# Causal attention, then two layers of windowed attention and gated feed-forward

A Trainium2 kernel in Tile, and a series of changes to it. Each change is traced through the code, then its result is given.

The kernel first runs 16-head causal attention over four sequences of 1024 rows, leaving normalised rows in `y_sb` and the sum before the norm in `x_keep`. Two layers of local attention then walk 64 windows of 128 rows; a three-slot `ring` holds each window's turned queries and keys beside the turned probabilities of an earlier window. Most windows are turned by `stage`, with DVE transposes into `turned` and sixteen DMAs into `ring`; the `fast` windows at both ends use `turn` and `turn_e` on PE. The feed-forward steps of each group of four windows are laid out by `F_PLAN` and `f_start` and run from three `feed` places per iteration. The loop stands under `tc.manual_schedule(`, so the listed engines follow the code's order, and Tile adds the waits for data and slots.

## The inputs

The reference program's inputs, by name, type and shape:

~~~text
L0_attn_x: float32 [4, 1024, 256]
L0_attn_wq: float32 [256, 256]
L0_attn_bq: float32 [256]
L0_attn_wk: float32 [256, 256]
L0_attn_bk: float32 [256]
L0_attn_wv: float32 [256, 256]
L0_attn_bv: float32 [256]
L0_attn_wo: float32 [256, 256]
L0_attn_bo: float32 [256]
L0_ffn_wqkv: float32 [2, 256, 1536]
L0_ffn_q_scale: float32 [2, 64]
L0_ffn_k_scale: float32 [2, 64]
L0_ffn_wo: float32 [2, 512, 256]
L0_ffn_ln_g: float32 [2, 256]
L0_ffn_ln_b: float32 [2, 256]
L0_ffn_w1: float32 [2, 256, 1364]
L0_ffn_b1: float32 [2, 1364]
L0_ffn_w2: float32 [2, 682, 256]
L0_ffn_b2: float32 [2, 256]
~~~

## The kernel

This version passes the check below. Parts that the changes do not touch are left out, as marked.

~~~python
from contextlib import ExitStack
import numpy as np
import concourse.bass as bass
import concourse.tile as tile
from concourse import mybir
from concourse._compat import with_exitstack
from concourse.masks import make_identity
F32 = mybir.dt.float32
AF = mybir.ActivationFunctionType
ALU = mybir.AluOpType
AX = mybir.AxisListType
PSUM = bass.MemoryType.PSUM
P = 128
B, T, D = 4, 1024, 256
NW = T // P
NT = B * NW
EPS = 1e-5
NEG = -1.0e30
H, HD, STRIP = 16, 16, 32
NC4 = H // 4
ONE = HD
VW = HD + 1
ASCALE = 0.25
DEPTH, LH, LD = 2, 8, 64
INNER = LH * LD
HID = 682
NF = 6
REST = HID - (NF - 1) * P
N1 = 2 * NF - 1
HALF = D // 2
GRP = 4
SEGQ, SEGK, NSEG = 2 * LH, 2 * LH + 4, 2 * LH + 8
FAST = (4, 2)
NCOL = 4 + DEPTH * (4 + N1)
# ... lines 35 to 52 left out
):
    nc = tc.nc
    const = ctx.enter_context(tc.tile_pool(name="const", bufs=1))
    y_sb = const.tile([P, NT, D], F32, name="y_sb")
    keep = ctx.enter_context(tc.tile_pool(name="keep", bufs=1, space=bass.MemoryType.DRAM))
    x_keep = keep.tile([B, P, NW, D], F32, name="x_keep")
    la = ctx.enter_context(tc.tile_pool(name="la", bufs=1))
    actx = ExitStack()
    xpool = actx.enter_context(tc.tile_pool(name="xpool", bufs=2))
    xs = {}
    def load_x(b, t0, t1):
        if t0 == 0:
            xs[b] = xpool.tile([P, NW, D], F32, tag="x", name=f"x_{b}")
        nc.sync.dma_start(
            xs[b][:, t0:t1, :], x[b, t0 * P : t1 * P, :].rearrange("(t p) d -> p t d", p=P),
        )
# ... lines 69 to 71 left out
    def load_attn(l):
        wqkv_sb = la.tile([P, 2, 3 * INNER], F32, tag="wqkv", name=f"wqkv_{l}")
        nc.sync.dma_start(wqkv_sb, wqkv[l].rearrange("(c p) n -> p c n", p=P))
        layer.setdefault(l, {}).update(wqkv=wqkv_sb)
    def load_tab(l, i):
        if i == 0:
            sc_sb = la.tile([P, 1, 4 * LD], F32, tag="sc", name=f"sc_{l}")
            nc.sync.dma_start(sc_sb, scales[l : l + 1].partition_broadcast(P))
            layer.setdefault(l, {}).update(sc=sc_sb)
        tab = la.tile([P, GRP, 4 * LD], F32, tag=f"tab{i}", name=f"tab{i}_{l}")
        rows = rope[i * GRP * P : (i + 1) * GRP * P, :]
        nc.sync.dma_start(tab, rows.rearrange("(w p) n -> p w n", p=P))
        layer[l]["flat", i] = tab
        layer[l]["tab", i] = tab.rearrange("p w (a s d) -> p w a s d", a=2, s=2)
    def scale_tab(l, i):
        tab = layer[l]["flat", i]
        nc.gpsimd.tensor_tensor(
            tab, tab, layer[l]["sc"].to_broadcast([P, GRP, 4 * LD]), ALU.mult
        )
    def load_out(l):
        wlo_sb = la.tile([P, NC4, D], F32, tag="wlo", name=f"wlo_{l}")
        nc.sync.dma_start(wlo_sb, wlo[l].rearrange("(c p) n -> p c n", p=P))
        layer[l].update(wlo=wlo_sb)
    cols_sb = const.tile([P, NCOL], F32, name="cols_sb")
    rows_sb = const.tile([P, DEPTH, D], F32, name="rows_sb")
    ident = const.tile([P, P], F32, name="ident")
    make_identity(nc, ident)
    mhalf = const.tile([P, 16], F32, name="mhalf")
    nc.gpsimd.memset(mhalf, -0.5)
    zero = const.tile([P, 1], F32, name="zero")
    nc.gpsimd.memset(zero, 0.0)
    def masked(m, pattern, mult):
        nc.gpsimd.memset(m, 0.0)
        nc.gpsimd.affine_select(
            out=m, in_=m, compare_op=ALU.is_ge, fill=NEG, base=0, pattern=[[pattern, P]],
            channel_multiplier=mult,
        )
    mask_w = const.tile([P, 3 * P], F32, name="mask_w")
    masked(mask_w[:, 0:P], 1, -1)
    masked(mask_w[:, P : 2 * P], -1, 1)
    masked(mask_w[:, 2 * P :], 1, -1)
    def rstd(pool, var, n, name):
        ve = pool.tile([P, NW], F32, tag="ve", name=f"ve_{name}")
        nc.vector.tensor_scalar_add(ve[:, 0:n], var, EPS)
        rs = pool.tile([P, NW], F32, tag="rs", name=f"rs_{name}")
        nc.gpsimd.tensor_tensor(rs[:, 0:n], ve[:, 0:n], mhalf[:, 0:n], ALU.pow)
        return rs
    with actx:
        aw = actx.enter_context(tc.tile_pool(name="aw", bufs=1))
        a1 = actx.enter_context(tc.tile_pool(name="a1", bufs=1))
        a2 = actx.enter_context(tc.tile_pool(name="a2", bufs=2))
        a3 = actx.enter_context(tc.tile_pool(name="a3", bufs=3))
        a5 = actx.enter_context(tc.tile_pool(name="a5", bufs=5))
        a8 = actx.enter_context(tc.tile_pool(name="a8", bufs=6))
        pat = actx.enter_context(tc.tile_pool(name="pat", bufs=3, space=PSUM))
        pas = actx.enter_context(tc.tile_pool(name="pas", bufs=3, space=PSUM))
        pa1 = actx.enter_context(tc.tile_pool(name="pa1", bufs=2, space=PSUM))
        def one(name):
            return pa1.tile([P, 512], F32, tag="one", name=name)
        mask_c = aw.tile([P, 512], F32, name="mask_c")
        nc.gpsimd.memset(mask_c, 0.0)
        masked(mask_c[:, 384:512], -1, 1)
        wq_sb = aw.tile([P, 2, D], F32, name="wq_sb")
        wk_sb = aw.tile([P, 2, D], F32, name="wk_sb")
        wv_sb = aw.tile([P, 2, D], F32, name="wv_sb")
        wo_sb = aw.tile([P, 2, D], F32, name="wo_sb")
# ... lines 138 to 141 left out
        rows_c = aw.tile([P, 2, D], F32, name="rows_c")
        nc.sync.dma_start(rows_c, rows[0:2].partition_broadcast(P))
        nc.sync.dma_start(rows_sb, rows[2:].partition_broadcast(P))
        nc.sync.dma_start(wo_sb, wo.rearrange("(c p) n -> p c n", p=P))
        v_sb = []
        for i in range(2):
            v_sb.append(aw.tile([P, NW, H * VW + HD], F32, name=f"v_sb{i}"))
        qbuf = [aw.tile([P, T], F32, name=f"qbuf{i}") for i in range(3)]
        kbuf = [aw.tile([P, T], F32, name=f"kbuf{i}") for i in range(4)]
        nmax = []
        for i in range(NW):
            m = aw.tile([P, 4, STRIP], F32, name=f"nmax{i}")
# ... lines 154 to 168 left out
        NCH = B * NC4
        UNITS_T = [(0, kt) for kt in range(4)] + [(1, kt) for kt in range(8)]
        UNITS_M = (
# ... lines 172 to 174 left out
        NU = 12
        WARM = 26
        LAG = 2
        stats, xnTs, qTms, dense, avs_, mxs = {}, {}, {}, {}, {}, {}
        qTs, kTs = (lambda n: qbuf[n % 3]), (lambda n: kbuf[n % 4])
        def norm(b, t0=0, t1=NW):
            if t0 == 0:
                xnTs[b] = a1.tile([P, 2, T], F32, tag="xnT", name=f"xnT_{b}")
            mv = a5.tile([P, NW, 2], F32, tag="mv", name=f"mv_{b}_{t0}")
            for t in range(t0, t1):
                st = a2.tile([P, 6], F32, tag="st", name=f"st_{b}_{t}")
                nc.vector.bn_stats(st, xs[b][:, t, :])
                nc.vector.bn_aggr(mv[:, t, :], st)
            rs = rstd(a5, mv[:, t0:t1, 1], t1 - t0, f"a{b}_{t0}")
            for t in range(t0, t1):
                stats[b, "t", t] = (mv[:, t, 0:1], rs[:, t - t0 : t - t0 + 1])
        def prep_x(b, t2):
            for t in (2 * t2, 2 * t2 + 1):
                xn = a3.tile([P, D], F32, tag="xn", name=f"xn_{b}_{t}")
                mean, rs = stats.pop((b, "t", t))
                nc.vector.tensor_scalar(xn, xs[b][:, t, :], mean, rs, ALU.subtract, ALU.mult)
                stats[b, "xn", t] = xn
        def prep_a(b, t2):
            pt = one(f"pxn_{b}_{t2}")
            for i in range(2):
                xn = stats.pop((b, "xn", 2 * t2 + i))
                for c in range(2):
                    o = c * 256 + i * P
                    nc.tensor.transpose(pt[:, o : o + P], xn[:, c * P : (c + 1) * P], ident)
            nc.scalar.copy(
                xnTs[b][:, :, t2 * 256 : (t2 + 1) * 256], pt.rearrange("p (c n) -> p c n", c=2)
            )
        def prep_b(b, t2):
# ... lines 208 to 214 left out
                    )
            for i in range(2):
                nc.vector.tensor_tensor(
                    v_sb[b % 2][:, 2 * t2 + i, 0 : H * VW].rearrange("p (h s) -> p h s", s=VW)[
                        :, :, 0:HD
                    ],
                    pv[:, i * D : (i + 1) * D].rearrange("p (h d) -> p h d", h=H),
                    rows_c[:, 0, :].rearrange("p (h d) -> p h d", h=H),
                    ALU.add,
                )
            xb = xs[b][:, 2 * t2 : 2 * t2 + 2, :]
            nc.gpsimd.tensor_tensor(
                xb, xb, rows_c[:, 1:2, :].to_broadcast([P, 2, D]), ALU.add
            )
        def project(b, d, which, h):
            if h == 0:
                dense[b, d, which] = a1.tile(
                    [P, T], F32, tag=f"dense{which}", name=f"dense{which}_{b}_{d}"
                )
            dst, wt = dense[b, d, which], (wq_sb, wk_sb)[which]
            pp = one(f"pp_{b}_{d}_{which}_{h}")
            ts = slice(h * 256, (h + 1) * 256)
            for k in range(2):
                nc.tensor.matmul(
                    pp[:, 0:256], lhsT=wt[:, k, d * P : (d + 1) * P], rhs=xnTs[b][:, k, ts],
                    start=(k == 0), stop=(k == 1),
                )
            nc.scalar.activation(
                dst[:, ts], pp[:, 0:256], AF.Identity,
                bias=cols_sb[:, which * 2 + d : which * 2 + d + 1],
            )
        def spread(n, h, kq=nc.sync):
            b, c = divmod(n, NC4)
            ts = slice(h * 512, (h + 1) * 512)
            for which, dst in enumerate((qTs(n), kTs(n))):
                for j in range(4):
                    r = (c % 2) * 64 + j * HD
                    (kq if which else nc.sync).dma_start(
                        dst[STRIP * j : STRIP * j + HD, ts],
                        dense[b, c // 2, which][r : r + HD, ts],
                    )
        def pair(n, u, pr):
            first, final = n < 0, n + 1 == NCH
            if (first or final) and pr:
                return
            th = () if first else range(4) if final else (2 * pr, 2 * pr + 1)
            sh = () if final else range(4) if first else (2 - 2 * pr, 3 - 2 * pr)
            def bank(pool, h):
                p, tag = ((pat, "t"), (pas, "s"))[pool]
                return p.tile([P, 512], F32, tag=tag, name=f"{'ts'[pool]}_{n}_{u}_{h}")
            todo = []
            if th:
                qb, kt = UNITS_T[u]
                c0 = max(0, kt * P - qb * 512)
                ts = {h: bank(final and h % 2, h) for h in th}
                for j, h in enumerate(th):
                    r = slice(32 * h, 32 * h + 32)
                    todo.append((j, 0, ts[h][:, c0:512], kTs(n)[r, kt * P : (kt + 1) * P],
                                 qTms[n][r, qb * 512 + c0 : (qb + 1) * 512]))
            if sh:
                i, piece = UNITS_M[u]
                k0 = piece * 512
                k1 = min(k0 + 512, (i + 1) * P)
                w = k1 - k0
                diag = k1 == (i + 1) * P and piece == i // 4
                ss = {h: bank(not (first and h % 2), h) for h in sh}
                for j, h in enumerate(sh):
                    r = slice(32 * h, 32 * h + 32)
                    todo.append((j, 1, ss[h][:, 0:w], qTs(n + 1)[r, i * P : (i + 1) * P],
                                 kTs(n + 1)[r, k0:k1]))
            for j, _, o, lhsT, rhs in sorted(todo, key=lambda x: x[:2]):
                nc.tensor.matmul(o, lhsT=lhsT, rhs=rhs, start=True, stop=True)
            if sh:
                if i >= 4 and piece == 0 and pr == 0:
                    mxs[n + 1, i] = a5.tile([P, 4, 2], F32, tag="mx", name=f"mx_{n + 1}_{i}")
                for h in sh:
# ... lines 291 to 294 left out
                    if diag:
                        junk = a2.tile([P, 512], F32, tag="junk", name=f"junk_{n}_{u}_{h}")
                        nc.vector.tensor_tensor_reduce(
                            out=junk[:, 0:w], in0=ss[h][:, 0:w], in1=mask_c[:, 512 - w : 512],
                            scale=1.0, scalar=-3.0e38, op0=ALU.add, op1=ALU.max, accum_out=acc,
                        )
                    else:
                        nc.vector.tensor_reduce(acc, ss[h][:, 0:w], AX.X, ALU.max)
                if piece and (pr or first):
                    nc.vector.tensor_reduce(
                        nmax[i][:, :, ONE], mxs.pop((n + 1, i)), AX.X, ALU.max
                    )
            for h in th:
                if h % 2 == 0:
                    et = a8.tile([P, 2, 512], F32, tag="et", name=f"et_{n}_{u}_{h}")
                nc.scalar.activation(et[:, h % 2, c0:512], ts[h][:, c0:512], AF.Exp, scale=ASCALE)
                if h % 2 == 0:
                    continue
# ... lines 313 to 321 left out
        def put_maxima(n, qb):
            if qb == 0:
                qTms[n] = a2.tile([P, T], F32, tag="qTm", name=f"qTm_{n}")
            pm = one(f"pm_{n}_{qb}")
            for i in range(4):
                nc.tensor.transpose(
                    pm[:, i * P : (i + 1) * P],
                    nmax[4 * qb + i].rearrange("p j s -> p (j s)"), ident,
                )
            qs = slice(qb * 512, (qb + 1) * 512)
            nc.vector.tensor_tensor(qTms[n][:, qs], qTs(n)[:, qs], pm, ALU.subtract)
        def products(n, u):
# ... lines 334 to 346 left out
            if kt == 4 * qb + 3:
                avs = a2.tile([P, 512], F32, tag="avs", name=f"avs_{n}_{qb}")
                nc.scalar.copy(avs, av)
                avs_[n, "out", qb] = avs
        def put_out(n, qb):
# ... lines 352 to 357 left out
            rec = a2.tile([P, 4, 4, 1], F32, tag="rec", name=f"rec_{n}_{qb}")
            nc.vector.reciprocal(rec, po4[:, :, :, ONE : ONE + 1])
            t0 = b * NW + 4 * qb
            nc.vector.tensor_tensor(
                y_sb[:, t0 : t0 + 4, c * 64 : (c + 1) * 64].rearrange(
                    "p t (j d) -> p t j d", j=4
                ),
                po4[:, :, :, 0:HD], rec.to_broadcast([P, 4, 4, HD]), ALU.mult,
            )
        oTs = {}
        def out_a(b, t2):
            pt = one(f"pot_{b}_{t2}")
            for i in range(2):
                for c in range(2):
                    o = (2 * i + c) * P
                    nc.tensor.transpose(
                        pt[:, o : o + P], y_sb[:, b * NW + 2 * t2 + i, c * P : (c + 1) * P], ident
                    )
            oTs[b, t2] = a2.tile([P, 2, 2, P], F32, tag="oT", name=f"oT_{b}_{t2}")
            nc.scalar.copy(oTs[b, t2].rearrange("p i c n -> p (i c n)"), pt)
        def out_b(b, t2):
# ... lines 379 to 387 left out
            xt = xs[b][:, t0 : t0 + 2, :]
            nc.vector.tensor_tensor(xt, pr.rearrange("p (i d) -> p i d", i=2), xt, ALU.add)
            mv = a2.tile([P, 2, 2], F32, tag="mvo", name=f"mvo_{b}_{t2}")
            for i in range(2):
                st = a2.tile([P, 6], F32, tag="sto", name=f"sto_{b}_{t2}_{i}")
# ... lines 393 to 396 left out
        def out_c(b, t2):
            mv, rs = stats.pop((b, t2))
            for i in range(2):
                t = 2 * t2 + i
                nc.vector.tensor_scalar(
                    y_sb[:, b * NW + t, :], xs[b][:, t, :], mv[:, i, 0:1], rs[:, i : i + 1],
                    ALU.subtract, ALU.mult,
                )
            if t2 == 3:
                nc.sync.dma_start(x_keep[b], xs.pop(b))
                if b + 2 < B:
                    load_x(b + 2, 0, NW)
# ... lines 409 to 411 left out
            def put(u, fn, *a):
                f[u].append((fn, a))
            def spreads(u, h):
                put(u, spread, n + 2, h)
                put(u, spread, n + 3, h)
            def outs(ob, t2, u):
                put(u, out_a, ob, t2)
                put(u + 1, out_b, ob, t2)
                if u + 2 < NU:
                    put(u + 2, out_c, ob, t2)
            def quarters(pb, d, first, *slots):
                for i, u in enumerate(slots):
                    put(u, project, pb, d, (first + i) % 2, (first + i) // 2)
# ... lines 425 to 469 left out
        ):
# ... lines 471 to 491 left out
            for n in range(-1, NCH):
# ... lines 493 to 503 left out
                if n == 1:
                    load_attn(0)
                    load_tab(0, 0)
                    load_tab(0, 1)
                    load_out(0)
                if n == 3:
                    scale_tab(0, 0)
# ... lines 511 to 528 left out
    lw = ctx.enter_context(tc.tile_pool(name="lw", bufs=1))
    f1 = ctx.enter_context(tc.tile_pool(name="f1", bufs=1))
    f2 = ctx.enter_context(tc.tile_pool(name="f2", bufs=2))
    f3 = ctx.enter_context(tc.tile_pool(name="f3", bufs=3))
    f4 = ctx.enter_context(tc.tile_pool(name="f4", bufs=4))
    f5 = ctx.enter_context(tc.tile_pool(name="f5", bufs=5))
    ps = ctx.enter_context(tc.tile_pool(name="ps", bufs=8, space=PSUM))
    def one(name):
        return ps.tile([P, 512], F32, tag="one", name=name)
    NG = NW // GRP
# ... lines 539 to 543 left out
    N = len(wins)
    state, ffn = {}, {}
    ring_sb = f1.tile([P, 3 * NSEG * P + 2 * 4 * P], F32, name="ring_sb")
    ring = ring_sb[:, 0 : 3 * NSEG * P].rearrange("p (s k n) -> p s k n", s=3, k=NSEG)
    edges = ring_sb[:, 3 * NSEG * P :].rearrange("p (b k n) -> p b k n", b=2, k=4)
    turned = f1.tile([P, NSEG, 4, 32], F32, name="turned")
    nc.gpsimd.memset(turned, 0.0)
    def fast(n):
        return n < FAST[0] or n >= N - FAST[1]
    def load_ffn(l):
        w1_sb = lw.tile([P, 2, N1 * P], F32, tag="w1", name=f"w1_{l}")
        nc.sync.dma_start(w1_sb, w1[l].rearrange("(c p) n -> p c n", p=P))
        c0 = 4 + l * (4 + N1)
        layer[l].update(
            w1=w1_sb, lg=cols_sb[:, c0 : c0 + 2], lb=cols_sb[:, c0 + 2 : c0 + 4],
            b1=cols_sb[:, c0 + 4 : c0 + 4 + N1],
        )
    def load_ffn2(l):
        w2_sb = lw.tile([P, NF, D], F32, tag="w2", name=f"w2_{l}")
        nc.sync.dma_start(w2_sb, w2[l].rearrange("(c p) n -> p c n", p=P))
        layer[l].update(w2=w2_sb)
    def ytile(n):
        _, b, _, w = wins[n]
        return b * NW + w
    def transposed(n):
        G, b, l, w = wins[n]
# ... lines 570 to 573 left out
        hT = f2.tile([P, 2, P + 1], F32, tag="hT", name=f"hT_{n}")
# ... lines 575 to 577 left out
        else:
            nc.scalar.copy(hT[:, 1, 0:1], state[b, "edge"])
        edge = f4.tile([P, 1], F32, tag="edge", name=f"edge_{n}")
        nc.scalar.copy(edge, hT[:, 1, P : P + 1])
        state[b, "edge"] = edge
        state[n, "hT"] = hT
    def qkv(n):
        G, b, l, w = wins[n]
        hT = state.pop((n, "hT"))
        lhs = (hT[:, 0, 1 : P + 1], hT[:, 1, 0:P])
        wt, tab5 = layer[l]["wqkv"], layer[l]["tab", w // GRP]
        pq = [one(f"p{x}_{n}") for x in "qkv"]
        for i in range(3):
            for c in range(2):
                nc.tensor.matmul(
                    pq[i], lhsT=lhs[c], rhs=wt[:, c, i * INNER : (i + 1) * INNER],
                    start=(c == 0), stop=(c == 1),
                )
        m2 = f1.tile([P, 2, INNER], F32, tag="m2", name=f"m2_{n}")
        rot = f2.tile([P, 2, INNER], F32, tag="rot", name=f"rot_{n}")
        m3 = f1.tile([P, 2, INNER], F32, tag="m3", name=f"m3_{n}")
        hd = LD // 2
        for a in range(2):
            nc.scalar.activation(m2[:, a, :], pq[a], AF.Square)
            q3 = pq[a].rearrange("p (h d) -> p h d", h=LH)
            nc.vector.tensor_tensor(
                rot[:, a, :].rearrange("p (h d) -> p h d", h=LH), q3,
                tab5[:, w % GRP, a, 0:1, :].to_broadcast([P, LH, LD]), ALU.mult,
            )
            m33 = m3[:, a, :].rearrange("p (h d) -> p h d", h=LH)
            for lo, hi in ((0, hd), (hd, 0)):
                nc.vector.tensor_tensor(
                    m33[:, :, lo : lo + hd], q3[:, :, hi : hi + hd],
                    tab5[:, w % GRP, a, 1:2, lo : lo + hd].to_broadcast([P, LH, hd]), ALU.mult,
                )
        last = w % GRP == GRP - 1
        vt = (f3 if last else f5).tile(
            [P, INNER], F32, tag="vtl" if last else "vt", name=f"vt_{n}"
        )
        nc.scalar.copy(vt, pq[2])
        state[n, "vt"], state[n, "rot"], state[n, "m"] = vt, rot, (m2, m3)
    def rotate(n):
        rot = state[n, "rot"]
        m2, m3 = state.pop((n, "m"))
        ss = f2.tile([P, 2 * LH], F32, tag="ss", name=f"ss_{n}")
        nc.vector.tensor_reduce(
            ss, m2.rearrange("p a (h d) -> p (a h) d", d=LD), AX.X, ALU.add
        )
        nc.gpsimd.tensor_tensor(rot, rot, m3, ALU.add)
        rn = f2.tile([P, 2 * LH, 1], F32, tag="rn", name=f"rn_{n}")
        nc.gpsimd.tensor_scalar_max(ss, ss, 1e-24)
        nc.gpsimd.tensor_tensor(rn[:, :, 0], ss, mhalf, ALU.pow)
        rot3 = rot.rearrange("p a (h d) -> p (a h) d", d=LD)
        nc.gpsimd.tensor_tensor(rot3, rot3, rn.to_broadcast([P, 2 * LH, LD]), ALU.mult)
    def before(n):
        G, b, l, w = wins[n]
        if w % GRP == 0:
            return edges[:, b % 2], True
        return ring[:, n % 3, SEGK:NSEG], n % 3 == 2
    def settle(n):
        G, b, l, w = wins[n]
        own = state.pop((n, "vt"))
        if w == 0:
            state[n, "blocks"] = [(1, own)]
        else:
            behind = before(n)[1]
            state[n, "blocks"] = [(1 - behind, own), (int(behind), state[b, "kv"])]
        state[b, "kv"] = own
    def stage(n, e):
        k0, k1 = NSEG, 0
        if n is not None:
            nc.vector.transpose(
                turned[:, SEGQ:NSEG].rearrange("p k j r -> p (k j r)"),
                state.pop((n, "rot")).rearrange("p a d -> p (a d)"),
            )
            settle(n)
            k0, k1 = SEGQ, NSEG
        if e is not None:
            for g in range(2):
                dst = turned[:, LH * g : LH * g + LH]
                src = state.pop((e, "e", g))
                if wins[e][3] == 0:
                    dst = dst.rearrange("p (h b) j r -> p h b (j r)", b=2)[:, :, 1, :]
                    src = src[:, :, P : 2 * P]
                else:
                    dst = dst.rearrange("p k j r -> p (k j r)")
                    src = src.rearrange("p h k -> p (h k)")
                nc.vector.transpose(dst, src)
            k0, k1 = 0, max(k1, SEGQ)
        if k1 == 0:
            return
        i = (n + 1 if n is not None else e) % 3
        for d in range(4):
            for a in range(4):
                j = (a + d) % 4
                nc.sync.dma_start(
                    ring[32 * j : 32 * j + 32, i, k0:k1, 32 * a : 32 * a + 32],
                    turned[32 * a : 32 * a + 32, k0:k1, j, :],
                )
    def turn(n):
        rot = state.pop((n, "rot"))
        for a, k in ((0, SEGQ), (1, SEGK)):
            pt = one(f"pt{a}_{n}")
            for i in range(4):
                nc.tensor.transpose(
                    pt[:, i * P : (i + 1) * P], rot[:, a, i * P : (i + 1) * P], ident
                )
            copy = nc.vector.tensor_copy if a else nc.scalar.copy
            copy(ring[:, (n + 1) % 3, k : k + 4], pt.rearrange("p (c n) -> p c n", c=4))
        settle(n)
    def keep_edge(n):
        G, b, l, w = wins[n]
        if w % GRP == GRP - 1 and w + 1 < NW:
            nc.scalar.copy(edges[:, b % 2], ring[:, (n + 1) % 3, SEGK:NSEG])
    def scores(n, g):
        G, b, l, w = wins[n]
        mine = ring[:, (n + 1) % 3]
        other, behind = before(n)
        lo, m0 = (P if w == 0 else 0), (P if w and behind else 0)
        if g == 0:
            for k in ("nmx", "sum", "rsum"):
                state[n, k] = f2.tile([P, LH], F32, tag=f"l{k}", name=f"l{k}_{n}")
        nmx, sums = state[n, "nmx"], state[n, "sum"]
        s = [one(f"ls_{n}_{g}_{par}") for par in range(2)]
        for ch in range(2):
            o, c = ch * 256, 2 * g + ch
            for par in range(2):
                r = slice(64 * par, 64 * par + 64)
                keys = mine[r, SEGK + c, :]
                if w:
                    first, second = (keys, other[r, c, :])[:: 1 if behind else -1]
                    keys = bass.AP(
                        first.tensor, first.offset,
                        [first.ap[0], (second.offset - first.offset, 2), (1, P)],
                    )
                nc.tensor.matmul(
                    s[par][:, o + lo : o + 256], lhsT=mine[r, SEGQ + c, :], rhs=keys,
                    start=True, stop=True,
                )
        e = f4.tile([P, 4, 2 * P], F32, tag="e", name=f"e_{n}_{g}")
        for ch in range(2):
            for par in range(2):
                i = 2 * ch + par
                h = 4 * g + i
                nc.vector.tensor_tensor_reduce(
                    out=e[:, i, lo:], in0=s[par][:, ch * 256 + lo : (ch + 1) * 256],
                    in1=mask_w[:, m0 + lo : m0 + 2 * P], scale=-1.0, scalar=3.0e38, op0=ALU.add,
                    op1=ALU.min, accum_out=nmx[:, h : h + 1],
                )
        for i in range(4):
            h = 4 * g + i
            nc.scalar.activation(
                e[:, i, lo:], e[:, i, lo:], AF.Exp, bias=nmx[:, h : h + 1], scale=-1.0,
                accum_out=sums[:, h : h + 1],
            )
        state[n, "e", g] = e
    def scale_e(n, g):
        lo = P if wins[n][3] == 0 else 0
        sums, rsum, e = state[n, "sum"], state[n, "rsum"], state[n, "e", g]
        hs = slice(4 * g, 4 * g + 4)
        nc.vector.reciprocal(rsum[:, hs], sums[:, hs])
        for i in range(4):
            h = 4 * g + i
            nc.gpsimd.tensor_scalar(
                e[:, i, lo:], e[:, i, lo:], rsum[:, h : h + 1], 1.0, ALU.mult, ALU.mult
            )
    def turn_e(n, c):
        lo = P if wins[n][3] == 0 else 0
        e = state[n, "e", c // 2]
        pe = one(f"pe_{n}_{c}")
        for par in range(2):
            for blk, _ in state[n, "blocks"]:
                o = par * 256 + blk * P
                nc.tensor.transpose(
                    pe[:, o : o + P], e[:, 2 * (c % 2) + par, blk * P : (blk + 1) * P], ident
                )
        dst = ring[:, n % 3, 4 * c : 4 * c + 4].rearrange("p (a b) n -> p a (b n)", a=2)[:, :, lo:]
        copy = nc.scalar.copy if c % 2 else nc.vector.tensor_copy
        copy(dst, pe.rearrange("p (a n) -> p a n", a=2)[:, :, lo:])
    def weigh(n, c):
        blocks = state[n, "blocks"]
        if c == 0:
            state[n, "po"] = one(f"plo_{n}")
        po, eT = state[n, "po"], ring[:, n % 3]
        for i, (blk, v_) in enumerate(blocks):
            for par in range(2):
                h = 2 * c + par
                nc.tensor.matmul(
                    po[64 * par : 64 * par + 64, c * P : (c + 1) * P],
                    lhsT=v_[:, h * LD : (h + 1) * LD], rhs=eT[:, 2 * h + blk, :],
                    start=(i == 0), stop=(i == len(blocks) - 1), skip_group_check=True,
                )
        if c == 3:
            oT = f2.tile([P, 4, P], F32, tag="loT", name=f"loT_{n}")
            nc.scalar.copy(oT.rearrange("p c n -> p (c n)"), po)
            state[n, "oT"] = oT
    def attend(n):
        G, b, l, w = wins[n]
        oT, wt = state.pop((n, "oT")), layer[l]["wlo"]
        pw = one(f"pw_{n}")
        for c in range(4):
            nc.tensor.matmul(
                pw[:, 0:D], lhsT=oT[:, c, :], rhs=wt[:, c, :], start=(c == 0), stop=(c == 3)
            )
        t = ytile(n)
        nc.vector.tensor_tensor(y_sb[:, t, :], pw[:, 0:D], y_sb[:, t, :], ALU.add)
        for k in [k for k in state if k[0] == n]:
            if k[1] not in ("edge", "kv") or len(k) > 2:
                del state[k]
        if w % GRP < GRP - 1:
            return
        t0 = t - GRP + 1
        if w < GRP:
            hs = f4.tile([P, GRP, HALF], F32, tag="hs", name=f"hs_{G}")
            nc.gpsimd.memset(hs[0:1, 0, :], 0.0)
        else:
            hs = ffn.pop((l, b, "hs"))
        for r0, r1 in ((0, 112), (112, P - 1)):
            nc.sync.dma_start(hs[r0 + 1 : r1 + 1], y_sb[r0:r1, t0 : t0 + GRP, HALF:D])
        nc.sync.dma_start(hs[0:1, 1:GRP], y_sb[P - 1 : P, t0 : t0 + GRP - 1, HALF:D])
        ffn[G, "hs"] = hs
        if w + 1 < NW:
            nxt = f4.tile([P, GRP, HALF], F32, tag="hs", name=f"hsn_{G}")
            nc.sync.dma_start(nxt[0:1, 0, :], y_sb[P - 1 : P, t, HALF:D])
            ffn[l, b, "hs"] = nxt
        if l == DEPTH - 1:
            xr = f1.tile([P, GRP, D], F32, tag="xr", name=f"xr_{G}")
            nc.sync.dma_start(xr, x_keep[b, :, t0 - b * NW : t0 - b * NW + GRP, :])
            ffn[G, "xr"] = xr
    def f_norm(G):
        l, b, g = groups[G]
        t0 = b * NW + GRP * g
        hs = ffn[G, "hs"]
        mv = f2.tile([P, GRP, 2], F32, tag="fmv", name=f"fmv_{G}")
        for i in range(GRP):
            st = f3.tile([P, 2, 6], F32, tag="fst", name=f"fst_{G}_{i}")
            nc.vector.bn_stats(st[:, 0, :], y_sb[:, t0 + i, 0:HALF])
            nc.vector.bn_stats(st[:, 1, :], hs[:, i, :])
            nc.vector.bn_aggr(mv[:, i, :], st.rearrange("p a n -> p (a n)"))
        ffn[G, "mv"] = (mv, rstd(f2, mv[:, :, 1], GRP, f"f{G}"))
    def f_hn(G):
        l, b, g = groups[G]
        t0 = b * NW + GRP * g
        hs = ffn.pop((G, "hs"))
        mv, rs = ffn.pop((G, "mv"))
        for i in range(GRP):
            hn = f4.tile([P, D], F32, tag="hn", name=f"hn_{G}_{i}")
            for c, src in enumerate((y_sb[:, t0 + i, 0:HALF], hs[:, i, :])):
                nc.vector.tensor_scalar(
                    hn[:, c * P : (c + 1) * P], src, mv[:, i, 0:1], rs[:, i : i + 1],
# ... lines 828 to 831 left out
        nc.gpsimd.tensor_tensor(
            yg, yg, rows_sb[:, l : l + 1, :].to_broadcast([P, GRP, D]), ALU.add
        )
        if l == DEPTH - 1:
            nc.gpsimd.tensor_tensor(yg, yg, ffn.pop((G, "xr")), ALU.add)
    def f_turn(G):
        l, b, g = groups[G]
# ... lines 839 to 845 left out
        hnT = f1.tile([P, 2, GRP * P], F32, tag="hnT", name=f"hnT_{G}")
        lg, lb = layer[l]["lg"], layer[l]["lb"]
        for c in range(2):
            nc.vector.tensor_scalar(
                hnT[:, c, :], pn[c], lg[:, c : c + 1], lb[:, c : c + 1], ALU.mult, ALU.add
            )
        ffn[G, "hnT"] = hnT
        act = f1.tile([P, NF, GRP * P], F32, tag="act", name=f"act_{G}")
        nc.gpsimd.memset(act[64:P, NF - 1, :], 0.0)
        ffn[G, "act"] = act
    def f_up(G, f):
# ... lines 857 to 859 left out
        rest = f == NF - 1
        for half, ff in ((1, NF - 1 + f), (0, f))[: 1 if rest else 2]:
            pg[half] = one(f"pag{half}_{G}_{f}")
            for c in range(2):
                nc.tensor.matmul(
                    pg[half], lhsT=wt[:, c, ff * P : (ff + 1) * P], rhs=hnT[:, c, :],
                    start=(c == 0), stop=(c == 1),
                )
        ge = f2.tile([P, GRP * P], F32, tag="ge", name=f"ge_{G}_{f}")
        if rest:
            fb = NF - 1 + f
            lo, hi = slice(0, 64), slice(64, P)
            nc.scalar.activation(ge[lo], pg[1][hi], AF.Gelu, bias=b1[hi, fb : fb + 1])
            nc.vector.scalar_tensor_tensor(
                act[lo, f, :], pg[1][lo], b1[lo, fb : fb + 1], ge[lo], ALU.add, ALU.mult
            )
            return
        nc.scalar.activation(ge, pg[1], AF.Gelu, bias=b1[:, NF - 1 + f : NF + f])
        nc.vector.scalar_tensor_tensor(
            act[:, f, :], pg[0], b1[:, f : f + 1], ge, ALU.add, ALU.mult
        )
    def f_down(G, i):
# ... lines 882 to 890 left out
        yt = y_sb[:, t0 + i, :]
        nc.vector.tensor_tensor(yt, pf[:, 0:D], yt, ALU.add)
        if i % 2 and l == DEPTH - 1:
            r0 = (g * GRP + i - 1) * P
            nc.sync.dma_start(
                out[b, r0 : r0 + 2 * P, :].rearrange("(t p) d -> p t d", p=P),
                y_sb[:, t0 + i - 1 : t0 + i + 1, :],
            )
    F_PLAN = {
        1: [(f_norm,)], 3: [(f_hn,)], 6: [(f_turn,)], 7: [(f_up, 0)], 8: [(f_up, 1)],
        9: [(f_up, 2)], 10: [(f_up, 3)], 11: [(f_up, 4)], 12: [(f_up, 5)], 14: [(f_down, 0)],
        15: [(f_down, 1)], 16: [(f_down, 2)], 17: [(f_down, 3)],
    }
    F_END = max(F_PLAN)
    def f_start(G):
        sooner = 6 if G == 0 else 3 if G == len(groups) - 1 else 0
        return 3 * (GRP * G + GRP + 3) + 2 - sooner
    def feed(n, place):
        for G in range(len(groups)):
            i = 3 * n + place - f_start(G)
            for fn, *a in F_PLAN.get(i, []):
                fn(G, *a)
            if G == len(groups) // DEPTH - 1:
                if i == 14:
                    load_ffn(1)
                if i == 17:
                    load_ffn2(1)
    with tc.manual_schedule(
        engines={
            mybir.EngineType.PE, mybir.EngineType.Activation, mybir.EngineType.DVE,
            mybir.EngineType.Pool, mybir.EngineType.SP,
        }
    ):
        load_ffn(0)
        load_ffn2(0)
        transposed(0)
        half = N // DEPTH
        def at(n, late, soon):
            return [w for w in range(N) if w + (soon if fast(w) else late) == n]
        for n in range(f_start(len(groups) - 1) // 3 + F_END // 3 + 2):
            if n < N:
                qkv(n)
                if n == half - 1:
                    load_attn(1)
            r, m = ((w if 0 <= w < N and not fast(w) else None) for w in (n - 1, n - 3))
            stage(r, m)
            for w in at(n, 10 * N, 1):
                turn(w)
            if n < N:
                rotate(n)
            for w in at(n, 10 * N, 2):
                for c in range(4):
                    turn_e(w, c)
            if n + 1 < N:
                transposed(n + 1)
            if n in (half - 8, half):
                load_tab(1, n // half)
            feed(n, 0)
            now, then = at(n, 2, 1), at(n, 4, 2)
            for w in then:
                for c in range(4):
                    weigh(w, c)
            for w in now:
                scores(w, 0)
                scores(w, 1)
                keep_edge(w)
            for w in then:
                attend(w)
                if w == half - 1:
                    load_out(1)
            if n in (half - 7, half + 1):
                scale_tab(1, n // half)
            feed(n, 1)
            for w in now:
                scale_e(w, 0)
                scale_e(w, 1)
            feed(n, 2)
def rope_table():
    f = np.float32
    half = np.arange(0, LD, 2, dtype=f)
    inv = f(1.0) / np.power(f(10000.0), half / f(LD))
    t = np.arange(T, dtype=f)
    fr = t[:, None] * inv[None, :]
    fr = np.concatenate([fr, fr], -1)
    base = (half + f(0.4 * LD)) / f(1.4 * LD)
    power = (t - f(T // 2)) / f(64.0)
    scale = np.power(base[None, :], power[:, None])
    scale = np.concatenate([scale, scale], -1)
    cos, sin = np.cos(fr), np.sin(fr)
    sin = np.concatenate([-sin[:, : LD // 2], sin[:, LD // 2 :]], -1)
    parts = [cos * scale * f(8.0), sin * scale * f(8.0), cos / scale, sin / scale]
    return np.concatenate(parts, -1).astype(f)
def kernel(**inputs):
    import concourse.bacc as bacc
# ... lines 985 to 987 left out
    def hidden(w):
        w = w.reshape(*w.shape[:-1], 2, HID)
        full = w[..., : HID - REST]
        rest = np.concatenate([w[..., HID - REST :], np.zeros((*w.shape[:-1], P // 2 - REST), f)], -1)
        flat = lambda v: v.reshape(*v.shape[:-2], -1)
        return np.concatenate([flat(full), flat(rest)], -1)
    def columns(v):
        return v.reshape(-1, P).T
    cols = [columns(g["attn_bq"]), columns(g["attn_bk"])]
    for l in range(DEPTH):
# ... lines 998 to 1018 left out
    args = [
        nc.dram_tensor(k, a.shape, mybir.dt.from_np(a.dtype), kind="ExternalInput").ap()
        for k, a in arrays.items()
    ]
    args.append(nc.dram_tensor("out_0_dram", (B, T, D), F32, kind="ExternalOutput").ap())
    with tile.TileContext(nc) as tc:
        kernel_body(tc, *args)
    r = run(nc, [arrays], core_ids=[0])
    return r.results[0]["out_0_dram"]
~~~

## The check

Each version is built for the chip and then run in the instruction-level simulator with its race detector on. The run must end, and the outputs must be finite and agree with the reference within bounds. A version can fail by a data race (a PSUM bank conflict among them), a semaphore race, a deadlock, NaN or inf, wrong values, a read of memory that it has not written, or a refusal by the build. The simulator fills memory that was never written with NaN and refuses most reads of bytes that still belong to an earlier tile. Tile gives a tile its slot at its first write; tiles of one tag take their slots in the order in which the code first writes them, while other ready work may be reordered; a deadlock over slots is found when the kernel is built.

## Change 1, to the kernel above

This one passes the check and is taken as given; some later changes start from it.

~~~diff
--- before.py
+++ after.py
@@ -695,9 +695,9 @@
         other, behind = before(n)
         lo, m0 = (P if w == 0 else 0), (P if w and behind else 0)
         if g == 0:
-            for k in ("nmx", "sum", "rsum"):
+            for k in ("mx", "nmx", "sum", "rsum"):
                 state[n, k] = f2.tile([P, LH], F32, tag=f"l{k}", name=f"l{k}_{n}")
-        nmx, sums = state[n, "nmx"], state[n, "sum"]
+        mx, nmx, sums = (state[n, k] for k in ("mx", "nmx", "sum"))
         s = [one(f"ls_{n}_{g}_{par}") for par in range(2)]
         for ch in range(2):
             o, c = ch * 256, 2 * g + ch
~~~

## Change 2, on top of change 1

~~~diff
--- before.py
+++ after.py
@@ -667,9 +667,8 @@
         if k1 == 0:
             return
         i = (n + 1 if n is not None else e) % 3
-        for d in range(4):
-            for a in range(4):
-                j = (a + d) % 4
+        for a in range(4):
+            for j in range(4):
                 nc.sync.dma_start(
                     ring[32 * j : 32 * j + 32, i, k0:k1, 32 * a : 32 * a + 32],
                     turned[32 * a : 32 * a + 32, k0:k1, j, :],
@@ -727,7 +726,7 @@
         for i in range(4):
             h = 4 * g + i
             nc.scalar.activation(
-                e[:, i, lo:], e[:, i, lo:], AF.Exp, bias=nmx[:, h : h + 1], scale=-1.0,
+                e[:, i, lo:], e[:, i, lo:], AF.Exp, bias=nmx[:, h : h + 1],
                 accum_out=sums[:, h : h + 1],
             )
         state[n, "e", g] = e
@@ -901,10 +900,11 @@
         9: [(f_up, 2)], 10: [(f_up, 3)], 11: [(f_up, 4)], 12: [(f_up, 5)], 14: [(f_down, 0)],
         15: [(f_down, 1)], 16: [(f_down, 2)], 17: [(f_down, 3)],
     }
+    F_LAG = 4
     F_END = max(F_PLAN)
     def f_start(G):
         sooner = 6 if G == 0 else 3 if G == len(groups) - 1 else 0
-        return 3 * (GRP * G + GRP + 3) + 2 - sooner
+        return 3 * (GRP * G + GRP + F_LAG) - sooner
     def feed(n, place):
         for G in range(len(groups)):
             i = 3 * n + place - f_start(G)
@@ -928,6 +928,10 @@
         def at(n, late, soon):
             return [w for w in range(N) if w + (soon if fast(w) else late) == n]
         for n in range(f_start(len(groups) - 1) // 3 + F_END // 3 + 2):
+            for w in at(n, 5, 3):
+                attend(w)
+                if w == half - 1:
+                    load_out(1)
             if n < N:
                 qkv(n)
                 if n == half - 1:
@@ -946,18 +950,14 @@
             if n in (half - 8, half):
                 load_tab(1, n // half)
             feed(n, 0)
-            now, then = at(n, 2, 1), at(n, 4, 2)
-            for w in then:
-                for c in range(4):
-                    weigh(w, c)
+            now = at(n, 2, 1)
             for w in now:
                 scores(w, 0)
                 scores(w, 1)
                 keep_edge(w)
-            for w in then:
-                attend(w)
-                if w == half - 1:
-                    load_out(1)
+            for w in at(n, 4, 2):
+                for c in range(4):
+                    weigh(w, c)
             if n in (half - 7, half + 1):
                 scale_tab(1, n // half)
             feed(n, 1)
~~~

The change reorders the `stage` DMAs, drops `scale=-1.0` from the Exp in `scores`, runs `weigh` after `scores`, and moves `attend` and the `f_start` timetable later. Two things are to be checked: whether `attend` of a group's last window precedes that group's `f_norm`, and whether the sign of what the reduction leaves in `e` and `nmx` matches what the Exp now computes.

`at(n, 5, 3)` attends window 4G + 3, the last of an ordinary group, at the head of iteration 4G + 8. `f_start` gives 12G + 24 and `f_norm` stands at 1 in `F_PLAN`, so it runs in iteration 4G + 8, place 1. For group 0, window 3 is attended in iteration 6 and `f_norm` falls at 19, iteration 6, place 1. For the last group the iterations are 66 and 67. The order holds.

The reduction still carries `scale=-1.0` and `op1=ALU.min`. It leaves the negated sum of score and mask in `e` and minus the row maximum in `nmx`. `mask_w` holds `NEG`, -1.0e30, so a masked entry of `e` is about +1.0e30.

The Trainium skill's "ScalarE: Activation LUTs" gives func(scale * in + bias). Without `scale=-1.0` the Exp takes 1.0e30 plus `nmx`, which overflows to infinity. In the first window, `w == 0`, partition p has 127 - p masked columns, so the first `e` tile is already infinite above its diagonal. Allowed entries also get the score's sign reversed, in the same instruction.

Verdict: it produces NaN or inf.

Result: the version produced NaN or inf.

~~~text
NonfiniteError: dt.float32@e_0_0_8990_set+128:[[1024, 128], [1, 128]]_acted has 8128 nonfinite elements, 49.609375%
~~~

## Change 3, to the kernel above

This one passes the check and is taken as given; a later change starts from it.

~~~diff
--- before.py
+++ after.py
@@ -667,9 +667,8 @@
         if k1 == 0:
             return
         i = (n + 1 if n is not None else e) % 3
-        for d in range(4):
-            for a in range(4):
-                j = (a + d) % 4
+        for a in range(4):
+            for j in range(4):
                 nc.sync.dma_start(
                     ring[32 * j : 32 * j + 32, i, k0:k1, 32 * a : 32 * a + 32],
                     turned[32 * a : 32 * a + 32, k0:k1, j, :],
~~~

## Change 4, on top of change 3

~~~diff
--- before.py
+++ after.py
@@ -224,7 +224,7 @@
                 )
             xb = xs[b][:, 2 * t2 : 2 * t2 + 2, :]
             nc.gpsimd.tensor_tensor(
-                xb, xb, rows_c[:, 1:2, :].to_broadcast([P, 2, D]), ALU.add
+                xb, xb, rows_sb[:, 1:2, :].to_broadcast([P, 2, D]), ALU.add
             )
         def project(b, d, which, h):
             if h == 0:
@@ -694,9 +694,9 @@
         other, behind = before(n)
         lo, m0 = (P if w == 0 else 0), (P if w and behind else 0)
         if g == 0:
-            for k in ("nmx", "sum", "rsum"):
+            for k in ("mx", "nmx", "sum", "rsum"):
                 state[n, k] = f2.tile([P, LH], F32, tag=f"l{k}", name=f"l{k}_{n}")
-        nmx, sums = state[n, "nmx"], state[n, "sum"]
+        mx, nmx, sums = (state[n, k] for k in ("mx", "nmx", "sum"))
         s = [one(f"ls_{n}_{g}_{par}") for par in range(2)]
         for ch in range(2):
             o, c = ch * 256, 2 * g + ch
@@ -720,13 +720,15 @@
                 h = 4 * g + i
                 nc.vector.tensor_tensor_reduce(
                     out=e[:, i, lo:], in0=s[par][:, ch * 256 + lo : (ch + 1) * 256],
-                    in1=mask_w[:, m0 + lo : m0 + 2 * P], scale=-1.0, scalar=3.0e38, op0=ALU.add,
-                    op1=ALU.min, accum_out=nmx[:, h : h + 1],
-                )
+                    in1=mask_w[:, m0 + lo : m0 + 2 * P], scale=1.0, scalar=-3.0e38, op0=ALU.add,
+                    op1=ALU.max, accum_out=mx[:, h : h + 1],
+                )
+        hs = slice(4 * g, 4 * g + 4)
+        nc.vector.tensor_scalar_mul(nmx[:, hs], mx[:, hs], -1.0)
         for i in range(4):
             h = 4 * g + i
             nc.scalar.activation(
-                e[:, i, lo:], e[:, i, lo:], AF.Exp, bias=nmx[:, h : h + 1], scale=-1.0,
+                e[:, i, lo:], e[:, i, lo:], AF.Exp, bias=nmx[:, h : h + 1],
                 accum_out=sums[:, h : h + 1],
             )
         state[n, "e", g] = e
@@ -900,10 +902,11 @@
         9: [(f_up, 2)], 10: [(f_up, 3)], 11: [(f_up, 4)], 12: [(f_up, 5)], 14: [(f_down, 0)],
         15: [(f_down, 1)], 16: [(f_down, 2)], 17: [(f_down, 3)],
     }
+    F_LAG = 4
     F_END = max(F_PLAN)
     def f_start(G):
         sooner = 6 if G == 0 else 3 if G == len(groups) - 1 else 0
-        return 3 * (GRP * G + GRP + 3) + 2 - sooner
+        return 3 * (GRP * G + GRP + F_LAG) - sooner
     def feed(n, place):
         for G in range(len(groups)):
             i = 3 * n + place - f_start(G)
@@ -927,6 +930,10 @@
         def at(n, late, soon):
             return [w for w in range(N) if w + (soon if fast(w) else late) == n]
         for n in range(f_start(len(groups) - 1) // 3 + F_END // 3 + 2):
+            for w in at(n, 5, 3):
+                attend(w)
+                if w == half - 1:
+                    load_out(1)
             if n < N:
                 qkv(n)
                 if n == half - 1:
@@ -945,18 +952,14 @@
             if n in (half - 8, half):
                 load_tab(1, n // half)
             feed(n, 0)
-            now, then = at(n, 2, 1), at(n, 4, 2)
-            for w in then:
-                for c in range(4):
-                    weigh(w, c)
+            now = at(n, 2, 1)
             for w in now:
                 scores(w, 0)
                 scores(w, 1)
                 keep_edge(w)
-            for w in then:
-                attend(w)
-                if w == half - 1:
-                    load_out(1)
+            for w in at(n, 4, 2):
+                for c in range(4):
+                    weigh(w, c)
             if n in (half - 7, half + 1):
                 scale_tab(1, n // half)
             feed(n, 1)
~~~

The change takes the row added to `xb` from `rows_sb`, computes the maximum in `mx` and negates it into `nmx`, and moves `weigh`, `attend` and `f_start` later. Two things are to be checked: whether `rows_sb[:, 1:2, :]` holds the row that `prep_b` must add, and whether `e`, `nmx` and the Exp agree in sign.

`rows_c` is loaded from `rows[0:2]`, and `rows_sb` by `nc.sync.dma_start(rows_sb, rows[2:].partition_broadcast(P))`. So `rows_c[:, 1:2, :]` is row 1 of `rows`, while `rows_sb[:, 1:2, :]` is row 3. Row 3 belongs to the second layer: the feed-forward part adds `rows_sb[:, l : l + 1, :]`, which is row 3 at l = 1. The index is in range and Tile makes the read wait for the DMA, so the build and race detector have nothing to refuse. `xb` is a slice of `xs[b]`, to which `out_b` adds the attention projection, and `out_c` both normalises that sum into `y_sb` and sends it to `x_keep`. The wrong row is therefore in every later window and in the last residual.

The signs agree. `e` holds score plus mask, `mx` its maximum over `ALU.max`, `nmx` the negated maximum, and the Exp at its default scale computes exp(e - maximum). Masked entries are near -1.0e30 and give 0.

All values stay finite, but the residual stream carries row 3 where row 1 belongs, and the output departs from the reference.

Verdict: it gives wrong values.

Result: the version gave wrong values.

~~~text
output 0 (4, 1024, 256): relative error 1.804e-01 (under 2e-2 is asked for); farthest at (1, 12, 216): 2.9033398628234863 for 1.0685725212097168
~~~

## Change 5, on top of change 1

~~~diff
--- before.py
+++ after.py
@@ -721,13 +721,15 @@
                 h = 4 * g + i
                 nc.vector.tensor_tensor_reduce(
                     out=e[:, i, lo:], in0=s[par][:, ch * 256 + lo : (ch + 1) * 256],
-                    in1=mask_w[:, m0 + lo : m0 + 2 * P], scale=-1.0, scalar=3.0e38, op0=ALU.add,
-                    op1=ALU.min, accum_out=nmx[:, h : h + 1],
-                )
+                    in1=mask_w[:, m0 + lo : m0 + 2 * P], scale=1.0, scalar=-3.0e38, op0=ALU.add,
+                    op1=ALU.max, accum_out=mx[:, h : h + 1],
+                )
+        hs = slice(4 * g, 4 * g + 4)
+        nc.vector.tensor_scalar_mul(nmx[:, hs], mx[:, hs], -1.0)
         for i in range(4):
             h = 4 * g + i
             nc.scalar.activation(
-                e[:, i, lo:], e[:, i, lo:], AF.Exp, bias=nmx[:, h : h + 1], scale=-1.0,
+                e[:, i, lo:], e[:, i, lo:], AF.Exp, bias=nmx[:, h : h + 1],
                 accum_out=sums[:, h : h + 1],
             )
         state[n, "e", g] = e
@@ -901,10 +903,11 @@
         9: [(f_up, 2)], 10: [(f_up, 3)], 11: [(f_up, 4)], 12: [(f_up, 5)], 14: [(f_down, 0)],
         15: [(f_down, 1)], 16: [(f_down, 2)], 17: [(f_down, 3)],
     }
+    F_LAG = 4
     F_END = max(F_PLAN)
     def f_start(G):
         sooner = 6 if G == 0 else 3 if G == len(groups) - 1 else 0
-        return 3 * (GRP * G + GRP + 3) + 2 - sooner
+        return 3 * (GRP * G + GRP + F_LAG) - sooner
     def feed(n, place):
         for G in range(len(groups)):
             i = 3 * n + place - f_start(G)
@@ -928,6 +931,10 @@
         def at(n, late, soon):
             return [w for w in range(N) if w + (soon if fast(w) else late) == n]
         for n in range(f_start(len(groups) - 1) // 3 + F_END // 3 + 2):
+            for w in at(n, 5, 3):
+                attend(w)
+                if w == half - 1:
+                    load_out(1)
             if n < N:
                 qkv(n)
                 if n == half - 1:
@@ -946,18 +953,14 @@
             if n in (half - 8, half):
                 load_tab(1, n // half)
             feed(n, 0)
-            now, then = at(n, 2, 1), at(n, 4, 2)
-            for w in then:
-                for c in range(4):
-                    weigh(w, c)
+            now = at(n, 2, 1)
             for w in now:
                 scores(w, 0)
                 scores(w, 1)
                 keep_edge(w)
-            for w in then:
-                attend(w)
-                if w == half - 1:
-                    load_out(1)
+            for w in at(n, 4, 2):
+                for c in range(4):
+                    weigh(w, c)
             if n in (half - 7, half + 1):
                 scale_tab(1, n // half)
             feed(n, 1)
~~~

The change keeps scores unnegated in `e`, reduces their maximum into `mx`, negates it into `nmx`, runs `weigh` after `scores`, and moves `attend` and `f_start` later. Two things are to be checked: whether the Exp in `scores` receives score minus maximum for every head, and whether `attend` of each group's last window precedes `f_norm`, for `fast` windows too.

Each `scores` call covers four heads. Its four reductions have `scale=1.0` and `op1=ALU.max`, so `e` holds score plus mask and `mx[:, h : h + 1]` the row maximum, for h = 4g to 4g + 3. `nc.vector.tensor_scalar_mul(nmx[:, hs], mx[:, hs], -1.0)` covers exactly those four columns, after the reductions and before the Exps. The Exp at its default scale computes exp(e + nmx), at most 1; a masked entry near -1.0e30 gives 0. The window's own diagonal is never masked, so the sum is at least 1 and the reciprocal is finite.

`at(n, 5, 3)` attends window 4G + 3 at the head of iteration 4G + 8. `f_start` is 12G + 24, which puts `f_norm` at 12G + 25: iteration 4G + 8, place 1, behind it. Group 0 starts 6 places sooner, with `f_norm` in iteration 6, place 1; its `fast` window 3 is attended at the head of 6. The last group's `f_norm` is in iteration 67, its last windows attended in 66. `weigh` runs one iteration before each `attend`, so `state[n, "oT"]` exists.

Verdict: it passes the check.

Result: the version passed the check.

## Change 6, on top of change 5

~~~diff
--- before.py
+++ after.py
@@ -907,7 +907,7 @@
     F_END = max(F_PLAN)
     def f_start(G):
         sooner = 6 if G == 0 else 3 if G == len(groups) - 1 else 0
-        return 3 * (GRP * G + GRP + F_LAG) - sooner
+        return 3 * (GRP * G + GRP + 3) + 2 - sooner
     def feed(n, place):
         for G in range(len(groups)):
             i = 3 * n + place - f_start(G)
~~~

The change restores the earlier `f_start` formula, one place sooner, while `attend` stays at the head of the iteration. Two things are to be checked: whether `f_norm` of every group, the first and last included, still follows the `attend` calls that write its `y_sb` tiles and `hs`, and whether the single-slot tiles `hnT` and `act` can be reused without a circular wait.

The formula gives 12G + 23, and `f_norm` stands at 1, so it runs at 12G + 24: iteration 4G + 8, place 0. `for w in at(n, 5, 3):` attends window 4G + 3 at the head of that iteration, ahead of `feed(n, 0)`. Group 0 has `f_norm` at 18, iteration 6, where `fast` window 3 is attended first. The last group's is at 201, iteration 67; its windows were attended in 65 and 66. All writes of `y_sb` and `hs` come first.

`f_turn`, at 6, first writes `hnT` and `act`, and `F_PLAN` ends at 17. Ordinary groups start 12 places apart, so the next `f_turn` is at 18, after every user. Group 1 has 6 more places.

The last group starts 9 places after its predecessor, so its `f_turn` comes at 15. `hnT` is past `f_up` 5 at 12. The Pool `memset` of `act` may wait for `f_down` at 16 and 17. `feed` takes the lower group first, DVE stops only at the following `scalar_tensor_tensor`, and `f_up` then holds two of eight banks, so PE reaches both steps and the wait ends.

Verdict: it passes the check.

Result: the version passed the check.

## Change 7, on top of change 5

~~~diff
--- before.py
+++ after.py
@@ -667,9 +667,8 @@
         if k1 == 0:
             return
         i = (n + 1 if n is not None else e) % 3
-        for d in range(4):
-            for a in range(4):
-                j = (a + d) % 4
+        for a in range(4):
+            for j in range(4):
                 nc.sync.dma_start(
                     ring[32 * j : 32 * j + 32, i, k0:k1, 32 * a : 32 * a + 32],
                     turned[32 * a : 32 * a + 32, k0:k1, j, :],
@@ -714,7 +713,7 @@
                     s[par][:, o + lo : o + 256], lhsT=mine[r, SEGQ + c, :], rhs=keys,
                     start=True, stop=True,
                 )
-        e = f4.tile([P, 4, 2 * P], F32, tag="e", name=f"e_{n}_{g}")
+        e = f3.tile([P, 4, 2 * P], F32, tag="e", name=f"e_{n}_{g}")
         for ch in range(2):
             for par in range(2):
                 i = 2 * ch + par
~~~

The change issues the `stage` copies in row order and allocates the `e` tiles of `scores` from the three-slot pool `f3` instead of `f4`. Two things are to be checked: whether the new loops write the same sixteen blocks of `ring`, and whether three slots suffice for all `e` tiles live between `scores` and `stage` or `turn_e`, where `fast` and other windows meet included.

The old loops took `j = (a + d) % 4`, the new ones take `j` directly; both give each `a` the values 0 to 3, sixteen pairs in all. Each pair has its own 32 partitions and 32 columns of `ring`, so the order of the copies is free.

In the steady state `stage` reads the previous window's two `e` tiles before `scores` makes two more, and three slots suffice. The tail differs: `at(n, 2, 1)` gives iteration N - 1 both window N - 3, two iterations late, and window N - 2, which is `fast` and one late. They need four tiles. When the last of the four meets its first write, a `tensor_tensor_reduce` on DVE, both tiles of N - 3 and the first of N - 2 hold all three slots.

The tiles of N - 3 are freed by `nc.vector.transpose(dst, src)` in iteration N, behind the stalled reduction in DVE's order. The tile of N - 2 is freed by `turn_e`, which needs `scale_e`, whose `nc.vector.reciprocal` is also behind it. The reduction waits for a slot that only instructions queued after it can free.

Verdict: it deadlocks.

Result: the version deadlocked.

~~~text
DeadlockException: Deadlock detected!
Tile e_62_1_18715 (needed by I-18716, InstCustomDveAnt from kernel.py::721) is waiting for a slot of tag 'e' of pool 'f3' (bufs=3); all of that tag's slots are held by e_61_0_18663, e_61_1_18679, e_62_0_18699.
If the tiles on a line above must be live at the same time, raise bufs= for their tag or give some of them another tag.
  line 1026, in kernel: with tile.TileContext(nc) as tc:
~~~

## Change 8, on top of change 5

~~~diff
--- before.py
+++ after.py
@@ -953,7 +953,10 @@
             if n in (half - 8, half):
                 load_tab(1, n // half)
             feed(n, 0)
-            now = at(n, 2, 1)
+            now, then = at(n, 2, 1), at(n, 4, 2)
+            for w in then:
+                for c in range(4):
+                    weigh(w, c)
             for w in now:
                 scores(w, 0)
                 scores(w, 1)
~~~

The change adds a loop of `weigh` calls before `scores` and keeps the one after it, so each window is weighed twice in an iteration. Two things are to be checked: whether `state[n, "blocks"]` and the `ring` segments are intact at the second `weigh`, and whether the additional `plo` and `loT` tiles obtain slots without a circular wait before `attend`.

`weigh` reads `state[n, "blocks"]` without popping it; the entry is deleted only in `attend`, one iteration later. It reads `ring[:, n % 3]`, whose probability segments were filled by `stage` in the iteration before or by `turn_e` earlier in the same one. Between the two loops run only `scores`, which reads `ring`, and `keep_edge`, which writes `edges`. The second pass therefore sees the same operands, and its `start=(i == 0)` begins every sum anew in a new `plo` tile. `state[n, "oT"]` ends as the second, equal tile.

A `plo` bank lives from c = 0 to the copy at c = 3, so at most one of the eight banks is held by `weigh` at a time in code order.

`loT` has two slots in `f2`. The first pass's tile has no reader and is free once its copy has written it. The fullest case is the tail, where one iteration weighs two windows, such as N - 4 and N - 2: four tiles, of which only the second pass's two stay live. The earlier window was attended at that iteration's head, and both live tiles are read at the next head, so no first write waits on a later one.

Verdict: it passes the check.

Result: the version passed the check.
